# A change to a kernel

A Trainium2 kernel in raw Bass. Each change is traced through the code before it is run; then its result is given, and at the end why.

## The inputs

From the reference program:

~~~python
kernel_name = 'mk_prb_d1_jaxref_r4_4ffff2'
~~~

The reference program's inputs, by name, type and shape:

~~~text
L0_attn_x: float32 [16, 512, 256]
L0_attn_log_lambda: float32 [64]
L0_attn_B_w: float32 [64, 256]
L0_attn_C_w: float32 [256, 64]
L0_attn_D_skip: float32 [256]
L0_attn_ssm_norm_w: float32 [256]
L0_attn_ffn_norm_w: float32 [256]
L0_attn_w1: float32 [688, 256]
L0_attn_w2: float32 [256, 688]
L0_attn_w3: float32 [688, 256]
L0_ffn_gate_w: float32 [32, 256]
L0_ffn_gate_bias: float32 [32]
L0_ffn_w_gate: float32 [32, 128, 256]
L0_ffn_w_up: float32 [32, 128, 256]
L0_ffn_w_down: float32 [32, 256, 128]
L0_ffn_sh_gate: float32 [256, 256]
L0_ffn_sh_up: float32 [256, 256]
L0_ffn_sh_down: float32 [256, 256]
~~~

## The kernel

This version passes the check below. Parts that the changes do not touch are left out, as marked.

~~~python
from contextlib import ExitStack
import concourse.bass as bass
from concourse import mybir
P = 128
F32 = mybir.dt.float32
BF16 = mybir.dt.bfloat16
U32 = mybir.dt.uint32
ALU = mybir.AluOpType
ACT = mybir.ActivationFunctionType
AX_X = mybir.AxisListType.X
ds = bass.ds
D = 256
# ... lines 13 to 16 left out
E = 32
# ... lines 18 to 20 left out
K = 8
INNER = 128
# ... lines 23 to 26 left out
ACCS = 4
ROW = D + 2
WEXP = 3 * D
GT = 4
G = GT * P
def is_(i, n):
    return isinstance(i, int) and i == n
class Steps:
    def __init__(self, eng, sem):
        self.eng, self.sem, self.base, self.n = eng, sem, 0, 0
# ... lines 37 to 39 left out
    def wait(self):
        self.eng.wait_ge(self.sem, self.base + self.n)
    def enter(self, i, per):
        self.start = (self.base, self.n, per)
        self.base, self.n = self.base + self.n + i * per, 0
    def leave(self, count):
        base, n, per = self.start
        assert self.n == per, (self.n, per)
        self.base, self.n = base + n + count * per, 0
def build(nc, x, log_lambda, BT, CT, D_skip, ssm_w, ssm_w_col, ffn_w_col, w13T, w2T, gateT, gate_bias, wexp,
          shguT, shdT, out):
    T = x.shape[0]
    NT = T // P
    GROUPS = T // G
    NTILE = T * K // P + E
    NSLOT = NTILE * P
    PAIRS = NTILE // 2
    RING = 8
# ... lines 58 to 69 stand in the diff
    with ExitStack() as ctx:
        def sb(name, shape, dt=F32):
            return ctx.enter_context(nc.sbuf_tensor(name, shape, dt))
        def sem(name):
            return ctx.enter_context(nc.semaphore(name))
        big = sb("big", [P, E * WEXP])
        xs = big[:, 0:NT * D].rearrange("p (t d) -> p t d", d=D)
# ... lines 77 to 95 left out
        before = sb("before", [P, P], BF16)
        ones_bf = sb("ones_bf", [P, P], BF16)
        codes = sb("codes", [P, NT], U32)
# ... lines 99 to 106 stand in the diff
        pad_starts = sb("pad_starts", [P, E], U32)
        bn6 = sb("bn6", [P, 2, GT, 6])
        mv4 = sb("mv4", [P, 2, GT, 2])
        mv = sb("mv", [P, NT, 2])
        rstd = sb("rstd", [P, NT])
        nmr = sb("nmr", [P, NT])
        rinv = sb("rinv", [P, NT])
        ssz = sb("ssz", [P, GT])
# ... lines 115 to 125 stand in the diff
        bu = take(GT * N_STATE).rearrange("p (t n) -> p t n", n=N_STATE)
# ... lines 127 to 132 stand in the diff
        at_h = at[0]
        h = take(CH * G).rearrange("p (f n) -> p f n", n=G)
        gate = [take(G) for _ in range(2)]
        at_part = at[0]
        part = [take(GT * D).rearrange("p (t d) -> p t d", d=D) for _ in range(2)]
        at[0] = at_h
        a0_xn = [take(GT * D).rearrange("p (t d) -> p t d", d=D) for _ in range(2)]
        a0_xT = [take(DC * G).rearrange("p (c n) -> p c n", c=DC) for _ in range(2)]
        a0_lT = [take(G)[0:E, :] for _ in range(2)]
        assert at[0] <= at_part
        spare = big[:, NT * D + 3 * W:]
# ... lines 144 to 151 stand in the diff
        repl = work
        masked_te, repl_te, sel_te, work_te = (
            a.rearrange("p (t e) -> p t e", e=E) for a in (masked, repl, sel, work))
        scores_te = scores.rearrange("p (t e) -> p t e", e=E)
        hi01, lo01, hi23, lo23 = (work[:, k * NT * NG:(k + 1) * NT * NG] for k in range(4))
        gs, rank, beats = (sel[:, k * NT * NG:(k + 1) * NT * NG] for k in range(3))
# ... lines 158 to 160 left out
        nt_u, full_u = nt_f.bitcast(U32), full_f.bitcast(U32)
        full = flat_meta[:, 7 * E:8 * E]
        den = flat_meta[:, 8 * E:8 * E + NT]
        te_cmp = sel[:, 0:TE_C * E].rearrange("p (c e) -> p c e", e=E)
        te_f = sel[:, TE_C * E:TE_C * E + TE_C]
# ... lines 166 to 186 stand in the diff
        consts_loaded = sem("consts_loaded")
        consts_made = sem("consts_made")
# ... lines 189 to 194 left out
        a0_xn_dve = sem("a0_xn_dve")
# ... lines 196 to 212 left out
        accs_zeroed = sem("accs_zeroed")
# ... lines 214 to 220 left out
        xn_ready = sem("xn_ready")
# ... lines 222 to 232 left out
        zT_ready = sem("zT_ready")
        gu_ready = sem("gu_ready")
        gate_ready = sem("gate_ready")
        h_made = sem("h_made")
# ... lines 237 to 245 stand in the diff
        rT_ready = sem("rT_ready")
        egu_ready = sem("egu_ready")
# ... lines 248 to 252 left out
        ey_act = sem("ey_act")
        ey_dve = sem("ey_dve")
# ... lines 255 to 272 stand in the diff
            for (s, _), v in zip(waits, values):
                eng.wait_ge(s, v)
# ... lines 275 to 288 stand in the diff
            return not isinstance(g, int) or 0 <= g < GROUPS
        def a0_groups(eng, body, step=None, per=0):
            for g in range(-LEAD, 4):
                body(g, g % 4)
            with eng.Fori(1, GROUPS // 4 - 1) as it:
                if step:
                    step.enter(it - 1, per)
                for j in range(4):
                    body(4 * it + j, j)
                if step:
# ... lines 299 to 304 stand in the diff
                body(i)
        def pairs(eng, body):
            for n in range(1, RING):
                body(n, n)
            with eng.Fori(0, PAIRS // RING - 2) as it:
                for q in range(RING):
                    body(RING * it + RING + q, q)
            for q in range(RING):
                body(PAIRS - RING + q, q)
        def store_padding(eng, half, done):
            eng.wait_ge(starts_ready, 1)
            eng.wait_ge(padded, 16)
            with eng.Fori(0, E // 2) as e:
                start = eng.value_load(pad_starts[0:1, ds(e + half * (E // 2), 1)], min_val=0, max_val=NSLOT)
                eng.dma_start(sorted_rows[ds(start, P), :], pad_row[:, :]).then_inc(done, 16)
        @block.sync
        def _(sp):
            def load_x(it):
                for j in range(4):
                    if not is_(it, 0):
                        sp.wait_ge(x_loaded[j], 16 * it)
# ... lines 326 to 329 left out
            for dst, src in ((bT[:, :, :], BT), (ssmw_col[:, :], ssm_w_col),
# ... lines 331 to 339 left out
                sp.dma_start(dst, src).then_inc(consts_loaded, 16)
            with sp.Fori(1, GROUPS // 4) as it:
                load_x(it)
            sp.wait_ge(consts_made, 1)
            sp.dma_start(sorted_rows[T * K:NSLOT, :].rearrange("(t p) w -> p t w", p=P),
# ... lines 345 to 381 stand in the diff
                        sp.wait_ge(ey_stored[q], 32 * it)
                    sp.dma_start(rows[q], sorted_rows[ds((RING * it + q) * 2 * P, 2 * P), :]
                                 .rearrange("(s p) w -> p s w", p=P)).then_inc(rows_loaded[q], 16)
# ... lines 385 to 398 stand in the diff
            step.done(nc.gpsimd.memset(ident[:, :], 0.0))
            step.done(nc.gpsimd.memset(before[:, :], 1.0))
            nc.gpsimd.memset(ones_bf[:, :], 1.0)
            for k in range(K):
# ... lines 403 to 410 left out
            step.wait()
# ... lines 412 to 416 left out
            nc.gpsimd.memset(restart_et[:, :].rearrange("p (e t) -> p e t", t=NT)[:, :, 0:1], 0.0)
            nc.gpsimd.iota(pad_row[:, D:D + 1].bitcast(U32), pattern=[[0, 1]], base=T, channel_multiplier=1
                           ).then_inc(consts_made, 1)
# ... lines 420 to 436 stand in the diff
                    if q >= 2:
                        waits.append((ey_stored[q - 2], 32 * it + 32))
                    elif not is_(it, 0):
                        waits.append((ey_stored[q + RING - 2], 32 * it))
                    apart(pool, *waits)
                    for s in range(2):
                        pool.indirect_dma_start(
                            out=accs[(2 * q + s) % ACCS],
                            out_offset=bass.IndirectOffsetOnAxis(ap=rows[q].bitcast(U32)[:, s, D:D + 1], axis=0),
                            in_=ey[q][:, s, :], in_offset=None, compute_op=ALU.add).then_inc(ey_stored[q], 16)
            first_apart(pool, PAIRS // RING, add_results)
        @block.scalar
        def _(act):
            step = Steps(act, act_step)
# ... lines 451 to 456 left out
            def a0_normalise(g, par):
                apart(act, (nmr_ready, g + 1))
                for t in range(GT // 2, GT):
                    i = g * GT + t
                    last = nc.scalar.activation(a0_xn[par][:, t, :], xs[:, ds(i, 1), :].rearrange("p t d -> p (t d)"),
                                                ACT.Identity, bias=nmr[:, ds(i, 1)], scale=rstd[:, ds(i, 1)])
                last.then_inc(a0_xn_act, 1)
# ... lines 464 to 471 left out
            def a0_keep_logits(g, par):
                act.wait_ge(a0_logits_ready, g + 1)
# ... lines 474 to 487 stand in the diff
            act.wait_ge(ms_x_ready, 1)
            nc.scalar.activation(rinv[:, :], rinv[:, :], ACT.Sqrt, bias=rms_eps[:, :]).then_inc(rms_x_ready, 1)
            a0_keep_logits(GROUPS - 1, 1)
# ... lines 491 to 495 left out
            def rms_z(n):
# ... lines 497 to 500 left out
                step.wait()
                nc.scalar.activation(ssz[:, :], ssz[:, :], ACT.Sqrt, bias=rms_eps[:, :], scale=1.0 / D
                                     ).then_inc(rms_z_ready, 1)
            def zT_copy(n):
# ... lines 505 to 507 left out
                last.then_inc(zT_ready, 1)
            def gate_tile(g, s):
                act.wait_ge(gu_ready, CH * g + s + 1)
                if not is_(g, 0) or s >= 2:
                    act.wait_ge(h_made, CH * g + s - 1)
# ... lines 513 to 526 stand in the diff
                    if not is_(g, 0) or s >= 2:
                        gate_tile(g, s)
                    if more and s == CH - 1:
# ... lines 530 to 543 stand in the diff
            act.wait_ge(consts_loaded, 16 * CONSTS)
            nc.scalar.activation(lam[:, :], loglam[:, :], ACT.Sigmoid).then_inc(lam_ready, 1)
            act.wait_ge(logits_kept, GROUPS)
# ... lines 547 to 564 left out
            def act_pair(n, q):
                e_gate(n, q % 2)
                if not is_(n, PAIRS - 1):
                    rT_copy(n + 1, (q + 1) % 2)
                e_out(n - 1, (q + RING - 1) % RING)
            rT_copy(0, 0)
            e_gate(0, 0)
# ... lines 572 to 584 stand in the diff
            tt, tsc = nc.vector.tensor_tensor, nc.vector.tensor_scalar
            def do(ins):
                step.done(ins)
                step.wait()
            def a0_stats(g, j):
                dve.wait_ge(x_loaded[j], 16 * (g // 4 + 1) if isinstance(g, int) else 4 * (g - j) + 16)
                for t in range(GT):
                    last = nc.vector.bn_stats(bn6[:, j % 2, t, :], xs[:, ds(g * GT + t, 1), :]
                                              .rearrange("p t d -> p (t d)"))
                step.done(last)
                apart(dve, (dve_step, step.base + step.n))
                for t in range(GT):
# ... lines 597 to 606 stand in the diff
                of_g = ds(g * GT, GT)
                dve.wait_ge(std_ready, g + 1)
                do(nc.vector.reciprocal(rstd[:, of_g], rstd[:, of_g]))
                do(nc.vector.scalar_tensor_tensor(nmr[:, of_g], mv[:, of_g, 0], -1.0, rstd[:, of_g],
                                                  ALU.mult, ALU.mult))
# ... lines 612 to 623 stand in the diff
                do(tt(sc.rearrange("p (t e) -> p t e", e=E), scores_te,
                      bias_row[:, :].unsqueeze(1).to_broadcast([P, NT, E]), ALU.add))
                v = [sc.rearrange("p (n j) -> p n j", j=EG)[:, :, j] for j in range(EG)]
                tt(hi01, v[0], v[1], ALU.max)
                tt(lo01, v[0], v[1], ALU.min)
                tt(hi23, v[2], v[3], ALU.max)
                do(tt(lo23, v[2], v[3], ALU.min))
# ... lines 631 to 639 left out
            def r_ranks(s):
                do(tt(beats_tg[:, :, 0:NG - s], gs_tg[:, :, 0:NG - s], gs_tg[:, :, s:NG], ALU.is_ge))
                do(tt(rank_tg[:, :, s:NG], rank_tg[:, :, s:NG], beats_tg[:, :, 0:NG - s], ALU.add))
                do(tt(rank_tg[:, :, 0:NG - s], rank_tg[:, :, 0:NG - s], beats_tg[:, :, 0:NG - s], ALU.subtract))
# ... lines 644 to 647 left out
            def r_top8(s):
                for j in range(2 * GT):
                    last = nc.vector.max(max8[:, s % 2, j, :], masked_te[:, 2 * GT * s + j, :])
                do(last)
                for j in range(2 * GT):
                    t = 2 * GT * s + j
                    last = nc.vector.match_replace(repl_te[:, t, :], max8[:, s % 2, j, :], masked_te[:, t, :], -1e30)
                step.done(last)
            def r_select():
                step.wait()
                tt(sel, repl, masked, ALU.not_equal).then_inc(sel_ready, 1)
# ... lines 659 to 662 left out
            def r_slots(b):
# ... lines 664 to 669 left out
                tt(work[:, r], work[:, r], ps[:, 7, :], ALU.add).then_inc(ranks_used, 1)
            def r_bases():
# ... lines 672 to 683 left out
                tsc(pad_starts[:, :], full, float(P), None, ALU.mult).then_inc(starts_ready, 1)
# ... lines 685 to 696 left out
            def r_tile_experts():
                do(nc.vector.tensor_copy(tile_f[:, :], tile_i[:, :]))
                do(tt(te_cmp, tile_f[:, :].unsqueeze(2).to_broadcast([P, TE_C, E]),
                      endt.unsqueeze(1).to_broadcast([P, TE_C, E]), ALU.is_ge))
                do(nc.vector.tensor_reduce(te_f, te_cmp, AX_X, ALU.add))
                do(tsc(te_f, te_f, float(E - 1), float(WEXP), ALU.min, ALU.mult))
                do(nc.vector.tensor_copy(te_u[:, :], te_f))
                dve.sem_inc(te_ready, 1)
                dve.sem_inc(routing_done, 1)
# ... lines 706 to 717 stand in the diff
                    elif 2 <= s < 6:
                        r_slots(s - 2)
                    elif s == 6:
                        r_bases()
                    elif s == 7:
# ... lines 723 to 729 stand in the diff
                    r_weights()
                    r_weight_sums()
# ... lines 732 to 738 stand in the diff
                   rinv[:, ds(n * GT, GT)].unsqueeze(2).to_broadcast([P, GT, N_STATE]), ALU.mult
                   ).then_inc(bu_scaled, 1)
            def scan(n):
                dve.wait_ge(buT_ready, n + 1)
                nc.vector.tensor_tensor_scan(hs, lam_b, ps[0:N_STATE, 1, :], 0.0, ALU.mult, ALU.add
                                             ).then_inc(hs_ready, 1)
            def make_x1(n, par):
# ... lines 746 to 749 left out
                do(tt(z, z, xn, ALU.add))
                dve.wait_ge(y_ready, n + 1)
                for b in range(2):
                    last = tt(x1[:, 2 * b:2 * b + 2, :], z[:, 2 * b:2 * b + 2, :],
                              ps[:, b, :].rearrange("p (t d) -> p t d", d=D), ALU.add)
# ... lines 755 to 761 stand in the diff
                for t in range(GT):
                    last = tsc(z[:, t, :], x1[:, t, :], rz[:, t:t + 1], None, ALU.mult)
                last.then_inc(z_ready, 1)
            def h_tile(g, s):
# ... lines 766 to 778 stand in the diff
                do(tt(eq_s, eq, slot_te[:, ds(i, 1), :].to_broadcast(shape), ALU.mult))
# ... lines 780 to 803 stand in the diff
                        scan(g + 1)
                    if more and s == 4:
                        make_x1(g + 1, 1 - par)
# ... lines 807 to 814 stand in the diff
            tt(rinv[:, :], rinv[:, :], rstd[:, :], ALU.mult).then_inc(ms_x_ready, 1)
            dve.wait_ge(consts_loaded, 16 * CONSTS)
            for c in range(DC):
                last = tsc(bT[:, c, :], bT[:, c, :], ssmw_col[:, c:c + 1], None, ALU.mult)
            last.then_inc(bT_folded, 1)
            nc.vector.memset(lam_b, 1.0)
            do(tt(skip_w[:, :], skip_w[:, :], ssmw_row[:, :], ALU.mult))
# ... lines 822 to 825 left out
            do(tsc(lam_b, lam_b, lam[:, :], None, ALU.mult))
            scan(0)
            for c in range(DC):
                for m in range(2):
                    last = tsc(w13[:, m, c, :], w13[:, m, c, :], ffnw_col[:, c:c + 1], None, ALU.mult)
            last.then_inc(w13_folded, 1)
# ... lines 832 to 838 stand in the diff
                dve.wait_ge(eg_ready, n + 1)
                tt(eh[par], eg[par], ps[:, 2 + par, :].rearrange("p (s u i) -> p s u i", s=2, u=2)[:, :, 1, :],
                   ALU.mult).then_inc(eh_ready, 1)
            def e_out(n, q):
                dve.wait_ge(ey_ready, n + 1)
                tsc(ey[q][:, 1, :], ps[:, 7, 0:D], rows[q][:, 1, D + 1:D + 2], None, ALU.mult
# ... lines 845 to 848 left out
            def dve_pair(n, q):
                e_hidden(n, q % 2)
                e_out(n - 1, (q + RING - 1) % RING)
                ehT_copy(n, q % 2)
            e_hidden(0, 0)
# ... lines 854 to 873 stand in the diff
            def a0_transpose(g, par):
                pe.wait_ge(a0_xn_dve, g + 1)
                pe.wait_ge(a0_xn_act, g + 1)
                for c in range(DC):
                    for t in range(GT):
                        last = tp(ps[:, 2 * par + c, t * P:(t + 1) * P], a0_xn[par][:, t, c * P:(c + 1) * P],
# ... lines 880 to 902 left out
            def rank_product(b):
                if b == 0:
                    pe.wait_ge(sel_et_ready, 1)
                    pe.wait_ge(part_ready, 1)
# ... lines 907 to 929 left out
            def y_product(n):
                pe.wait_ge(hs_ready, n + 1)
                for t in range(GT):
                    last = mm(ps[:, t // 2, (t % 2) * D:(t % 2 + 1) * D], hs[:, t * P:(t + 1) * P], cT[:, :],
                              start=True, stop=True)
                last.then_inc(y_ready, 1)
            def gu_product(g, s):
                if not is_(g, 0) or s >= 2:
                    pe.wait_ge(h_made, CH * g + s - 1)
                m = f_rows(s)
                src = xT if s < 2 else zT
                w = shgu if s < 2 else w13
                lo = P * (s if s < 2 else s - 2)
# ... lines 943 to 947 left out
            def down_product(g):
                pe.wait_ge(h_made, CH * (g + 1) - 1)
                if not is_(g, 0):
                    pe.wait_ge(part_ready, g)
                for t in range(GT):
                    for s in range(CH):
                        m = f_rows(s)
                        if t == 0 and s == CH - 1:
                            pe.wait_ge(h_made, CH * (g + 1))
# ... lines 957 to 960 left out
            def pe_group(g, par):
                more = not is_(g, GROUPS - 1)
                for s in range(CH):
                    if not is_(g, 0) or s >= 2:
                        gu_product(g, s)
                    if is_(g, 1) and 2 <= s < 6:
                        rank_product(s - 2)
                    if s == 1:
                        pe.wait_ge(zT_ready, g + 1)
                    if more and s == 1:
                        transpose_group(g + 1, xn, xn_ready, xposed)
                    if more and s == 2:
                        bu_product(g + 1)
                    if more and s == 3:
                        bu_transpose(g + 1)
                    if more and s == 4:
                        y_product(g + 1)
                down_product(g)
                if more:
                    transpose_group(g + 1, z, z_ready, zposed)
            transpose_group(0, xn, xn_ready, xposed)
            pe.wait_ge(bT_folded, 1)
            pe.wait_ge(consts_loaded, 16 * CONSTS)
# ... lines 984 to 991 stand in the diff
            def r_transpose(n, q):
                pe.wait_ge(rows_loaded[q], 16 // RING * (n - q) + 16)
                for s in range(2):
                    for c in range(DC):
                        j = 2 * s + c
                        last = tp(ps[:, q % 2, j * P:(j + 1) * P], rows[q][:, s, c * P:(c + 1) * P], ident[:, :])
# ... lines 998 to 1024 left out
            def pe_pair(n, q):
                e_gu(n, q % 2, offsets_of(q % 4 + 2))
                if not is_(n, PAIRS - 1):
                    r_transpose(n + 1, (q + 1) % RING)
                e_down(n - 1, (q + 1) % 2, offsets_of(q % 4 + 1))
                if q % 4 == 3 and not is_(n, PAIRS - 1):
# ... lines 1031 to 1044 stand in the diff
    from concourse.bass_utils import run_bass_kernel_spmd
    a = {k.replace("L0_attn_", "").replace("L0_ffn_", "f_"): np.asarray(v) for k, v in inputs.items()}
    def split(m):
        return m.reshape(-1, P, m.shape[1]).transpose(1, 0, 2)
    gu = np.concatenate([a["f_w_gate"], a["f_w_up"]], axis=1).transpose(2, 0, 1)
    gu = gu.reshape(DC, P, E, 2 * INNER).transpose(1, 2, 0, 3).reshape(P, E, DC * 2 * INNER)
    wexp = np.concatenate([gu, a["f_w_down"].transpose(2, 0, 1)], axis=2).reshape(P, E * WEXP)
# ... lines 1052 to 1076 left out
~~~

## The check

Each version is built for the chip and then run in the instruction-level simulator with its race detector on. The run must end, and the outputs must be finite and agree with the reference within bounds. A version can fail by a data race, a semaphore race, a deadlock, NaN or inf, wrong values, a read of memory that it has not written, or a refusal by the build. The simulator fills memory that was never written with NaN and refuses most reads of bytes that still belong to an earlier tile.

## Change 1, to the kernel above

~~~diff
--- before.py
+++ after.py
@@ -58,12 +58,16 @@
     CH = FT + SHARED // P
     TE_C = -(-NTILE // P)
     W = NT * E
+    MAIN = GROUPS - 3
     FIRST = 2
-    BATCH = 5
+    BATCH = 6
     LAST = FIRST + NT // BATCH
+    CHUNK = 5
     FW = 2 * D
-    FN = T * D // (P * FW)
-    assert LAST == GROUPS - 2 and GROUPS == 16 and PAIRS % RING == 0 and NT % 4 == 0
+    UT = P * FW // D
+    UNITS = MAIN * G // UT
+    assert LAST == MAIN - 1 and GROUPS == 16 and BATCH % 2 == 0 and PAIRS % RING == 0 and RING == CH
+    assert all(CHUNK * (g - 1) <= min(BATCH * (g - 1), GT * (g + 2)) for g in range(FIRST, LAST + 1))
     sorted_rows = nc.dram_tensor("sorted_rows", [NSLOT + P, ROW], F32).ap()
     accs = [nc.dram_tensor(f"acc{a}", [T + P, D], F32).ap() for a in range(ACCS)]
     tile_expert_dram = nc.dram_tensor("tile_expert_dram", [P * TE_C], U32).ap()
@@ -99,8 +103,9 @@
         order_c = sb("order_c", [P, K])
         ln_eps = sb("ln_eps", [P, 1])
         rms_eps = sb("rms_eps", [P, 1])
-        stage = sb("stage", [P, K, ROW])
-        stage_idx = sb("stage_idx", [P, K], U32)
+        stages = [sb(f"stage{j}", [P, K, ROW]) for j in range(2)]
+        stage_idx = [sb(f"stage_idx{j}", [P, K], U32) for j in range(2)]
+        x_tail = sb("x_tail", [P, GT, D])
         meta = sb("meta", [P, 3, K // 2, E])
         eq, eq_w, eq_s = (meta[:, j, :, :] for j in range(3))
         pad_row = sb("pad_row", [P, ROW])
@@ -115,11 +120,12 @@
         rz = sb("rz", [P, GT])
         te_u = sb("te_u", [P, TE_C], U32)
         te_row = sb("te_row", [1, P * TE_C], U32)
-        arena = sb("arena", [P, 13824])
+        ARENA = 13568
+        arena = sb("arena", [P, ARENA])
         at = [0]
         def take(n):
             at[0] += n
-            assert at[0] <= 13824
+            assert at[0] <= ARENA
             return arena[:, at[0] - n:at[0]]
         xn = take(GT * D).rearrange("p (t d) -> p t d", d=D)
         xT = take(DC * G).rearrange("p (c n) -> p c n", c=DC)
@@ -127,6 +133,7 @@
         hs = take(G)[0:N_STATE, :]
         lam_b = take(G)[0:N_STATE, :]
         x1 = take(GT * D).rearrange("p (t d) -> p t d", d=D)
+        at_z = at[0]
         z = take(GT * D).rearrange("p (t d) -> p t d", d=D)
         at_zT = at[0]
         zT = take(DC * G).rearrange("p (c n) -> p c n", c=DC)
@@ -144,8 +151,8 @@
         sel_et = spare[:, 0:W // 2].bitcast(BF16)
         restart_te = spare[:, W // 2:W].bitcast(BF16)
         restart_et = sb("restart_et", [P, 512], BF16)
-        work = stage[:, :, :].rearrange("p k w -> p (k w)")[:, 0:W]
-        sel = sb("sel", [P, W])[:, :]
+        flat_stages = [st[:, :, :].rearrange("p k w -> p (k w)") for st in stages]
+        work, sel = (st[:, 0:W] for st in flat_stages)
         logits, masked = tables[:, 0, :], tables[:, 0, :]
         scores = tables[:, 1, :]
         sc = tables[:, 2, :]
@@ -166,21 +173,29 @@
         tile_i = sb("tile_i", [P, TE_C], U32)
         tile_f = sb("tile_f", [P, TE_C])
         max8 = sb("max8", [P, 2, GT * 2, K])
+        rows = [st[:, 2 * ROW * j:2 * ROW * (j + 1)].rearrange("p (s w) -> p s w", w=ROW)
+                for st in flat_stages for j in range(RING // 2)]
         at[0] = 0
-        rows = [take(2 * ROW).rearrange("p (s w) -> p s w", w=ROW) for _ in range(RING)]
+        eg = [take(2 * INNER).rearrange("p (s i) -> p s i", i=INNER) for _ in range(2)]
+        eh = [take(2 * INNER).rearrange("p (s i) -> p s i", i=INNER) for _ in range(2)]
+        assert at[0] <= GT * D
+        at[0] = at_z
         rT = [take(2 * D) for _ in range(2)]
         assert at[0] <= at_zT
-        at[0] = at_zT
-        eg = [take(2 * INNER).rearrange("p (s i) -> p s i", i=INNER) for _ in range(2)]
-        eh = [take(2 * INNER).rearrange("p (s i) -> p s i", i=INNER) for _ in range(2)]
-        assert at[0] <= at_h
         at[0] = at_h
+        ey = [take(2 * D).rearrange("p (s d) -> p s d", d=D) for _ in range(RING)]
         ehT = [take(2 * P) for _ in range(2)]
-        ey = [take(2 * D).rearrange("p (s d) -> p s d", d=D) for _ in range(RING)]
         assert at[0] <= at_part
-        at[0] = 0
-        f_in = [[big[:, (ACCS * q + a) * FW:(ACCS * q + a + 1) * FW] for a in range(ACCS)] for q in range(4)]
-        f_out = [take(FW) for _ in range(4)]
+        at_big = [0]
+        def take_big(n):
+            at_big[0] += n
+            return big[:, at_big[0] - n:at_big[0]]
+        f_in = [[take_big(FW) for _ in range(ACCS)] for _ in range(4)]
+        f_out = [take_big(FW) for _ in range(4)]
+        f_tail = [[take_big(GT * D).rearrange("p (t d) -> p t d", d=D) for _ in range(ACCS)]
+                  for _ in range(MAIN, GROUPS)]
+        x_last = take_big(GT * D).rearrange("p (t d) -> p t d", d=D)
+        assert at_big[0] <= E * WEXP
         ps = ctx.enter_context(nc.psum_tensor("ps", [P, 8, 512], F32))
         x_loaded = [sem(f"x_loaded{j}") for j in range(4)]
         router_loaded = sem("router_loaded")
@@ -237,9 +252,11 @@
         down_ready = sem("down_ready")
         part_ready = sem("part_ready")
         part_stored = [sem(f"part_stored{j}") for j in range(2)]
-        stage_x = [sem(f"stage_x{j}") for j in range(2)]
-        stage_meta = [sem(f"stage_meta{j}") for j in range(2)]
-        scattered = [sem(f"scattered{j}") for j in range(2)]
+        stage_x = [sem(f"stage_x{j}") for j in range(4)]
+        stage_meta = [sem(f"stage_meta{j}") for j in range(4)]
+        scattered = [sem(f"scattered{j}") for j in range(4)]
+        x_tail_loaded = sem("x_tail_loaded")
+        x_last_loaded = sem("x_last_loaded")
         wexp_loaded = sem("wexp_loaded")
         rows_loaded = [sem(f"rows_loaded{j}") for j in range(RING)]
         rposed = sem("rposed")
@@ -255,18 +272,26 @@
         ey_stored = [sem(f"ey_stored{j}") for j in range(RING)]
         f_loaded = [sem(f"f_loaded{j}") for j in range(4)]
         f_summed = [sem(f"f_summed{j}") for j in range(4)]
+        f_tail_loaded = [sem(f"f_tail_loaded{g}") for g in range(MAIN, GROUPS)]
         f_stored = [sem(f"f_stored{j}") for j in range(4)]
         block = ctx.enter_context(nc.Block())
         CONSTS = 13
         def f_rows(s):
             return P if s < CH - 1 else D_FF - (FT - 1) * P
-        HALVES = {0: [0], 1: [1], 3: [2], 4: [3], 5: [4], 6: [5], 7: [6]}
-        LATE_HALVES = [7, 8, 9]
+        HALVES = {s: [s] for s in range(CH)}
+        LATE_HALVES = range(CH, 2 * BATCH)
         def staged(g, halves):
             if isinstance(g, int) and not FIRST <= g <= LAST:
                 return []
-            return [((g - FIRST) * BATCH + i // 2, i % 2) for i in halves
+            return [((g - FIRST) * BATCH + i // 2, i // 2 % 2, i % 2) for i in halves
                     if not is_(g, LAST) or i // 2 < NT % BATCH]
+        F_STEPS = {MAIN: [2, 3, 5, 6, 7, CH, CH, CH], MAIN + 1: [*range(CH), CH], MAIN + 2: [*range(CH), CH]}
+        assert sum(map(len, F_STEPS.values())) == UNITS
+        def f_steps(g, s):
+            if not isinstance(g, int) or g < MAIN:
+                return []
+            first = sum(len(F_STEPS[k]) for k in range(MAIN, g))
+            return [first + i for i, at_s in enumerate(F_STEPS[g]) if at_s == s]
         def apart(eng, *waits):
             values = [v if isinstance(v, int) else eng.to_reg(v) for _, v in waits]
             eng.wait_ge(consts_made, 1)
@@ -275,14 +300,14 @@
         def groups(eng, body, step=None, per=0):
             for g in range(3):
                 body(g, g % 2)
-            with eng.Fori(0, (GROUPS - 6) // 2) as it:
+            with eng.Fori(0, (MAIN - 5) // 2) as it:
                 if step:
                     step.enter(it, per)
                 for j in range(2):
                     body(2 * it + 3 + j, 1 - j)
                 if step:
-                    step.leave((GROUPS - 6) // 2)
-            for g in range(GROUPS - 3, GROUPS):
+                    step.leave((MAIN - 5) // 2)
+            for g in range(MAIN - 2, MAIN):
                 body(g, g % 2)
         LEAD = 3
         def exists(g):
@@ -299,6 +324,10 @@
                     step.leave(GROUPS // 4 - 2)
             for g in range(GROUPS - 4, GROUPS):
                 body(g, g % 4)
+        def x_of(g):
+            if is_(g, GROUPS - 2):
+                return x_tail[:, :, :]
+            return x_last if is_(g, GROUPS - 1) else xs[:, ds(g * GT, GT), :]
         def first_apart(eng, count, body):
             body(0)
             with eng.Fori(1, count) as i:
@@ -345,37 +374,47 @@
                          pad_row[:, :].unsqueeze(1).to_broadcast([P, E, ROW])).then_inc(padded, 16)
             for acc in accs:
                 sp.dma_start(acc[T:, :], pad_row[:, 0:D]).then_inc(accs_zeroed, 16)
+            def zero_acc(a, g):
+                sp.dma_start(accs[a][ds(g * G, G), :].rearrange("(t p) d -> p t d", p=P),
+                             pad_row[:, 0:D].unsqueeze(1).to_broadcast([P, GT, D])).then_inc(accs_zeroed, 16)
             def zero_accs(g):
                 for a in range(1, ACCS):
                     sp.wait_ge(h_made, CH * g + 2 * a)
-                    sp.dma_start(accs[a][ds(g * G, G), :].rearrange("(t p) d -> p t d", p=P),
-                                 pad_row[:, 0:D].unsqueeze(1).to_broadcast([P, GT, D])).then_inc(accs_zeroed, 16)
+                    zero_acc(a, g)
+                if isinstance(g, int) and g < GROUPS - MAIN:
+                    for a in range(ACCS):
+                        zero_acc(a, MAIN + g)
             def turn_tile_experts():
                 sp.wait_ge(te_ready, 1)
                 sp.dma_start(tile_expert_dram.rearrange("(p c) -> p c", c=TE_C), te_u[:, :]).then_inc(te_stored, 16)
                 sp.wait_ge(te_stored, 16)
                 sp.dma_start(te_row[:, :], tile_expert_dram.rearrange("(a n) -> a n", a=1)).then_inc(te_loaded, 16)
+            def load_wexp(lo, hi):
+                sp.dma_start(big[:, lo:hi], wexp[:, lo:hi]).then_inc(wexp_loaded, 16)
             def store_part(g, par):
                 zero_accs(g)
                 if is_(g, 1):
                     store_padding(sp, 0, padded)
+                if is_(g, LAST):
+                    sp.wait_ge(stage_x[3], NT // 2)
+                    sp.wait_ge(stage_meta[3], NT // 2)
+                    load_wexp((LAST - FIRST) * CHUNK * D, NT * D + 3 * W)
                 sp.wait_ge(part_ready, g + 1)
                 sp.dma_start(accs[0][ds(g * G, G), :].rearrange("(t p) d -> p t d", p=P), part[par]
                              ).then_inc(part_stored[par], 16)
                 if is_(g, 1):
                     turn_tile_experts()
-                if is_(g, LAST):
-                    sp.wait_ge(stage_x[1], NT)
-                    lo = (LAST - FIRST) * BATCH * D
-                    sp.dma_start(big[:, lo:], wexp[:, lo:]).then_inc(wexp_loaded, 16)
-                elif not isinstance(g, int) or FIRST <= g < LAST:
-                    sp.wait_ge(stage_x[1], BATCH * (g + (1 - FIRST)))
-                    sp.dma_start(big[:, ds((g - FIRST) * BATCH * D, BATCH * D)],
-                                 wexp[:, ds((g - FIRST) * BATCH * D, BATCH * D)]).then_inc(wexp_loaded, 16)
+                if is_(g, 2):
+                    load_wexp(NT * D + 3 * W, E * WEXP)
+                if not isinstance(g, int) or FIRST <= g < LAST:
+                    sp.wait_ge(stage_x[3], BATCH // 2 * (g - 1))
+                    at = (g - FIRST) * CHUNK * D
+                    sp.dma_start(big[:, ds(at, CHUNK * D)], wexp[:, ds(at, CHUNK * D)]).then_inc(wexp_loaded, 16)
             groups(sp, store_part)
-            sp.wait_ge(scattered[0], 16 * (K // 2) * NT)
-            sp.wait_ge(scattered[1], 16 * (K // 2) * NT)
-            sp.wait_ge(h_made, CH * GROUPS)
+            sp.dma_start(x_tail[:, :, :], x[(GROUPS - 2) * G:(GROUPS - 1) * G, :].rearrange("(t p) d -> p t d", p=P)
+                         ).then_inc(x_tail_loaded, 16)
+            for j in range(4):
+                sp.wait_ge(scattered[j], 16 * (K // 2) * (NT // 2))
             def load_rows(it):
                 for q in range(RING):
                     if not is_(it, 0):
@@ -385,14 +424,37 @@
             first_apart(sp, PAIRS // RING, load_rows)
             for q in range(RING):
                 sp.wait_ge(ey_stored[q], 32 * (PAIRS // RING))
-            def load_sums(it):
-                for q in range(4):
-                    if not is_(it, 0):
-                        sp.wait_ge(f_summed[q], it)
-                    for a in range(ACCS):
-                        sp.dma_start(f_in[q][a], accs[a][ds((4 * it + q) * (T // FN), T // FN), :]
-                                     .rearrange("(p k) d -> p (k d)", p=P)).then_inc(f_loaded[q], 16)
-            first_apart(sp, FN // 4, load_sums)
+            def load_sums(u):
+                for a in range(ACCS):
+                    sp.dma_start(f_in[u % 4][a], accs[a][u * UT:(u + 1) * UT, :].rearrange("(p k) d -> p (k d)", p=P)
+                                 ).then_inc(f_loaded[u % 4], 16)
+            def load_tail_sums(g):
+                for a in range(ACCS):
+                    sp.dma_start(f_tail[g - MAIN][a], accs[a][g * G:(g + 1) * G, :]
+                                 .rearrange("(t p) d -> p t d", p=P)).then_inc(f_tail_loaded[g - MAIN], 16)
+            def store_sums(u):
+                sp.wait_ge(f_summed[u % 4], u // 4 + 1)
+                sp.dma_start(out[u * UT:(u + 1) * UT, :].rearrange("(p k) d -> p (k d)", p=P), f_out[u % 4]
+                             ).then_inc(f_stored[u % 4], 16)
+                if u + 4 < UNITS:
+                    load_sums(u + 4)
+            for u in range(4):
+                load_sums(u)
+            sp.dma_start(x_last, x[(GROUPS - 1) * G:, :].rearrange("(t p) d -> p t d", p=P)
+                         ).then_inc(x_last_loaded, 16)
+            for g in range(MAIN, GROUPS):
+                for s in range(CH + 1):
+                    if s == 4:
+                        load_tail_sums(g)
+                    for u in f_steps(g, s):
+                        store_sums(u)
+                sp.wait_ge(part_ready, g + 1)
+                sp.dma_start(out[g * G:(g + 1) * G, :].rearrange("(t p) d -> p t d", p=P), part[g % 2]
+                             ).then_inc(part_stored[g % 2], 16)
+            for q in range(4):
+                sp.wait_ge(f_stored[q], 16 * len(range(q, UNITS, 4)))
+            for par in range(2):
+                sp.wait_ge(part_stored[par], 16 * GROUPS // 2)
         @block.gpsimd
         def _(pool):
             step = Steps(pool, pool_step)
@@ -420,17 +482,19 @@
             store_padding(pool, 1, padded_by_pool)
             pool.wait_ge(padded_by_pool, 16 * (E // 2))
             pool.wait_ge(padded, 16 * (E // 2 + 1))
-            def scatter_tile(i):
-                for half in range(2):
-                    apart(pool, (stage_x[half], i + 1), (stage_meta[half], i + 1))
+            def scatter_tiles(it):
+                for j in range(4):
+                    par, half = divmod(j, 2)
+                    apart(pool, (stage_x[j], it + 1), (stage_meta[j], it + 1))
                     for k in range(K // 2 * half, K // 2 * (half + 1)):
                         pool.indirect_dma_start(
-                            out=sorted_rows, out_offset=bass.IndirectOffsetOnAxis(ap=stage_idx[:, k:k + 1], axis=0),
-                            in_=stage[:, k, :], in_offset=None).then_inc(scattered[half], 16)
-            first_apart(pool, NT, scatter_tile)
-            pool.wait_ge(accs_zeroed, 16 * (ACCS + (ACCS - 1) * GROUPS))
-            pool.wait_ge(part_stored[0], 16 * GROUPS // 2)
-            pool.wait_ge(part_stored[1], 16 * GROUPS // 2)
+                            out=sorted_rows,
+                            out_offset=bass.IndirectOffsetOnAxis(ap=stage_idx[par][:, k:k + 1], axis=0),
+                            in_=stages[par][:, k, :], in_offset=None).then_inc(scattered[j], 16)
+            first_apart(pool, NT // 2, scatter_tiles)
+            pool.wait_ge(accs_zeroed, 16 * (ACCS + (ACCS - 1) * MAIN + ACCS * (GROUPS - MAIN)))
+            for par in range(2):
+                pool.wait_ge(part_stored[par], 16 * len(range(par, MAIN, 2)))
             def add_results(it):
                 for q in range(RING):
                     waits = [(ey_act, RING * it + (q + 1)), (ey_dve, RING * it + (q + 1))]
@@ -474,14 +538,14 @@
                 nc.scalar.activation(logits[:, ds(g * GT * E, GT * E)], ps[:, 6 + par, 0:GT * E], ACT.Copy
                                      ).then_inc(logits_kept, 1)
             def act_a0(g, j):
+                if exists(g + 2):
+                    a0_normalise(g + 2, j % 2)
                 if exists(g + 1):
                     a0_copy(g + 1, (j + 1) % 2)
                 if exists(g + 3):
                     a0_std(g + 3)
                 if exists(g):
                     a0_copy_products(g, j % 2)
-                if exists(g + 2):
-                    a0_normalise(g + 2, j % 2)
                 if exists(g - 1):
                     a0_keep_logits(g - 1, (j + 1) % 2)
             a0_groups(act, act_a0)
@@ -513,14 +577,15 @@
                 m = f_rows(s)
                 nc.scalar.activation(gate[s % 2][0:m, :], ps[0:m, 2 + 2 * (s % 2), :], ACT.Silu
                                      ).then_inc(gate_ready, 1)
-            def stage_half(i, half):
-                if is_(i, 0):
+            def stage_half(i, par, half):
+                if isinstance(i, int) and i < 2:
                     act.wait_ge(routing_done, 1)
                 else:
-                    apart(act, (scattered[half], 16 * (K // 2) * i))
-                nc.scalar.activation(stage[:, K // 2 * half:K // 2 * (half + 1), 0:D],
+                    apart(act, (scattered[2 * par + half], 8 * K * (i - par)))
+                nc.scalar.activation(stages[par][:, K // 2 * half:K // 2 * (half + 1), 0:D],
                                      xs[:, ds(i, 1), :].to_broadcast([P, K // 2, D]), ACT.Identity,
-                                     bias=nmr[:, ds(i, 1)], scale=rstd[:, ds(i, 1)]).then_inc(stage_x[half], 1)
+                                     bias=nmr[:, ds(i, 1)], scale=rstd[:, ds(i, 1)]
+                                     ).then_inc(stage_x[2 * par + half], 1)
             def act_group(g, par):
                 more = not is_(g, GROUPS - 1)
                 for s in range(CH):
@@ -530,14 +595,14 @@
                         rms_z(g + 1)
                     if more and s == 1:
                         xT_copy(g + 1)
-                    for i, half in staged(g, HALVES.get(s, [])):
-                        stage_half(i, half)
+                    for tile_half in staged(g, HALVES[s]):
+                        stage_half(*tile_half)
                     if is_(g, 1) and s == 0:
                         act.wait_ge(sel_ready, 1)
                         nc.scalar.activation(sel_et.rearrange("p (e t) -> p t e", t=NT), sel_te, ACT.Copy
                                              ).then_inc(sel_et_ready, 1)
-                for i, half in staged(g, LATE_HALVES):
-                    stage_half(i, half)
+                for tile_half in staged(g, LATE_HALVES):
+                    stage_half(*tile_half)
                 if more:
                     zT_copy(g + 1)
             xT_copy(0)
@@ -572,13 +637,8 @@
             rT_copy(1, 1)
             pairs(act, act_pair)
             e_out(PAIRS - 1, RING - 1)
-            with act.Fori(0, FN // 4) as it:
-                for q in range(4):
-                    act.wait_ge(f_summed[q], it + 1)
-                    act.dma_start(out[ds((4 * it + q) * (T // FN), T // FN), :].rearrange("(p k) d -> p (k d)", p=P),
-                                  f_out[q]).then_inc(f_stored[q], 16)
-            for q in range(4):
-                act.wait_ge(f_stored[q], 16 * (FN // 4))
+            for g in range(MAIN, GROUPS):
+                act_group(g, g % 2)
         @block.vector
         def _(dve):
             step = Steps(dve, dve_step)
@@ -597,10 +657,10 @@
                     last = nc.vector.bn_aggr(mv4[:, j % 2, t, :], bn6[:, j % 2, t, :])
                 do(last)
                 nc.vector.tensor_copy(mv[:, ds(g * GT, GT), :], mv4[:, j % 2, :, :]).then_inc(var_ready, 1)
-            def normalise(dst, g, tiles):
+            def normalise(dst, src, g, tiles):
                 for t in range(tiles):
                     i = g * GT + t
-                    last = tsc(dst[:, t, :], xs[:, ds(i, 1), :].rearrange("p t d -> p (t d)"),
+                    last = tsc(dst[:, t, :], src[:, t, :],
                                rstd[:, ds(i, 1)], nmr[:, ds(i, 1)], ALU.mult, ALU.add)
                 return last
             def a0_normalise(g, par):
@@ -612,12 +672,12 @@
                 dve.sem_inc(nmr_ready, 1)
                 if not isinstance(g, int) or g >= 2:
                     dve.wait_ge(a0_xposed, g - 1)
-                normalise(a0_xn[par], g, GT // 2).then_inc(a0_xn_dve, 1)
+                normalise(a0_xn[par], xs[:, of_g, :], g, GT // 2).then_inc(a0_xn_dve, 1)
             def dve_a0(g, j):
+                if exists(g + 2):
+                    a0_normalise(g + 2, j % 2)
                 if exists(g + 3):
                     a0_stats(g + 3, (j + 3) % 4)
-                if exists(g + 2):
-                    a0_normalise(g + 2, j % 2)
             a0_groups(dve, dve_a0, step, 16)
             def r_pairs():
                 dve.wait_ge(scores_ready, 1)
@@ -706,12 +766,20 @@
             def route(g, s):
                 if is_(g, 0):
                     if s == 0:
+                        r_pairs()
+                    elif s == 1:
                         r_groups()
-                    elif s < CH - 1:
-                        r_ranks(s)
+                    elif s < 5:
+                        r_ranks(s - 1)
+                    elif s == 5:
+                        r_ranks(4)
+                        r_ranks(5)
+                    elif s == 6:
+                        r_ranks(6)
+                        r_ranks(7)
                     else:
-                        r_ranks(s)
                         r_mask()
+                        r_top8(0)
                 elif is_(g, 1):
                     if s == 1:
                         r_order()
@@ -723,7 +791,7 @@
                         r_slot_table()
             def route_late(g):
                 if is_(g, 0):
-                    for s in range(NT // (2 * GT)):
+                    for s in range(1, NT // (2 * GT)):
                         r_top8(s)
                     r_select()
                 elif is_(g, 1):
@@ -732,7 +800,7 @@
                     r_weight_table()
                     r_tile_experts()
             def a1_norm(n):
-                normalise(xn, n, GT).then_inc(xn_ready, 1)
+                normalise(xn, x_of(n), n, GT).then_inc(xn_ready, 1)
             def bu_scale(n):
                 dve.wait_ge(bu_ready, n + 1)
                 tt(bu, ps[:, 0, 0:GT * N_STATE].rearrange("p (t n) -> p t n", n=N_STATE),
@@ -755,7 +823,7 @@
                 last.then_inc(x1_ready, 1)
                 dve.wait_ge(x1_ready, n + 1)
                 dve.wait_ge(part_stored[par], 8 * (n - par))
-                tt(part[par], xs[:, ds(n * GT, GT), :], x1, ALU.add)
+                tt(part[par], x_of(n), x1, ALU.add)
             def make_z(n):
                 dve.wait_ge(rms_z_ready, n + 1)
                 do(nc.vector.reciprocal(rz[:, :], ssz[:, :]))
@@ -766,13 +834,14 @@
                 m = f_rows(s)
                 dve.wait_ge(gate_ready, CH * g + s + 1)
                 tt(h[0:m, s, :], gate[s % 2][0:m, :], ps[0:m, 3 + 2 * (s % 2), :], ALU.mult).then_inc(h_made, 1)
-            def stage_meta_half(i, half):
+            def stage_meta_half(i, par, half):
                 ks = slice(K // 2 * half, K // 2 * (half + 1))
                 shape = [P, K // 2, E]
-                if is_(i, 0):
+                stage = stages[par]
+                if isinstance(i, int) and i < 2:
                     dve.wait_ge(routing_done, 1)
                 else:
-                    dve.wait_ge(scattered[half], 16 * (K // 2) * i)
+                    dve.wait_ge(scattered[2 * par + half], 8 * K * (i - par))
                 do(tt(eq, order_te[:, ds(i, 1), :].to_broadcast(shape),
                       order_c[:, ks].unsqueeze(2).to_broadcast(shape), ALU.is_equal))
                 tt(eq_w, eq, weight_te[:, ds(i, 1), :].to_broadcast(shape), ALU.mult)
@@ -780,24 +849,47 @@
                 nc.vector.tensor_reduce(stage[:, ks, D + 1], eq_w, AX_X, ALU.add)
                 nc.vector.tensor_copy(stage[:, ks, D].bitcast(U32), codes[:, ds(i, 1)].to_broadcast([P, K // 2]))
                 with nc.allow_low_precision(reason="one term of each sum isn't zero, an integer below 2**24"):
-                    nc.vector.tensor_reduce(stage_idx[:, ks], eq_s, AX_X, ALU.add
-                                            ).then_inc(stage_meta[half], 1)
+                    nc.vector.tensor_reduce(stage_idx[par][:, ks], eq_s, AX_X, ALU.add
+                                            ).then_inc(stage_meta[2 * par + half], 1)
             def finish_part(g, par):
                 dve.wait_ge(down_ready, g + 1)
                 for b in range(2):
                     last = tt(part[par][:, 2 * b:2 * b + 2, :], part[par][:, 2 * b:2 * b + 2, :],
                               ps[:, 6 + b, :].rearrange("p (t d) -> p t d", d=D), ALU.add)
                 last.then_inc(part_ready, 1)
+            def sum_accs(u):
+                y = f_in[u % 4]
+                dve.wait_ge(f_loaded[u % 4], 16 * ACCS * (u // 4 + 1))
+                tt(y[0], y[0], y[1], ALU.add)
+                do(tt(y[2], y[2], y[3], ALU.add))
+                if u >= 4:
+                    dve.wait_ge(f_stored[u % 4], 16 * (u // 4))
+                tt(f_out[u % 4], y[0], y[2], ALU.add).then_inc(f_summed[u % 4], 1)
+            def sum_tail_accs(g):
+                y = f_tail[g - MAIN]
+                dve.wait_ge(f_tail_loaded[g - MAIN], 16 * ACCS)
+                tt(y[0], y[0], y[1], ALU.add)
+                do(tt(y[2], y[2], y[3], ALU.add))
+                do(tt(y[0], y[0], y[2], ALU.add))
+                do(tt(part[g % 2], part[g % 2], y[0], ALU.add))
             def dve_group(g, par):
                 more = not is_(g, GROUPS - 1)
+                if is_(g, MAIN):
+                    dve.wait_ge(x_tail_loaded, 16)
+                if is_(g, MAIN + 1):
+                    dve.wait_ge(x_last_loaded, 16)
                 if more:
                     a1_norm(g + 1)
                 for s in range(CH):
+                    if is_(g, MAIN):
+                        dve.wait_ge(ey_stored[s], 32 * (PAIRS // RING))
                     if not is_(g, 0) or s >= 2:
                         h_tile(g, s)
                     route(g, s)
-                    for i, half in staged(g, HALVES.get(s, [])):
-                        stage_meta_half(i, half)
+                    for tile_half in staged(g, HALVES[s]):
+                        stage_meta_half(*tile_half)
+                    for u in f_steps(g, s):
+                        sum_accs(u)
                     if more and s == 2:
                         bu_scale(g + 1)
                     if more and s == 3:
@@ -807,8 +899,12 @@
                 if more:
                     make_z(g + 1)
                 route_late(g)
-                for i, half in staged(g, LATE_HALVES):
-                    stage_meta_half(i, half)
+                for tile_half in staged(g, LATE_HALVES):
+                    stage_meta_half(*tile_half)
+                for u in f_steps(g, CH):
+                    sum_accs(u)
+                if isinstance(g, int) and g >= MAIN:
+                    sum_tail_accs(g)
                 finish_part(g, par)
             a1_norm(0)
             do(tt(rinv[:, :], mv[:, :, 1], rstd[:, :], ALU.mult))
@@ -832,7 +928,6 @@
             make_x1(0, 0)
             h_tile(0, 0)
             h_tile(0, 1)
-            r_pairs()
             make_z(0)
             groups(dve, dve_group, step, 2 * (4 * BATCH + 3))
             def e_hidden(n, par):
@@ -854,20 +949,8 @@
             ehT_copy(0, 0)
             pairs(dve, dve_pair)
             e_out(PAIRS - 1, RING - 1)
-            def sum_accs(it):
-                for q in range(4):
-                    y = f_in[q]
-                    dve.wait_ge(f_loaded[q], 16 * ACCS * (it + 1))
-                    tt(y[0], y[0], y[1], ALU.add)
-                    do(tt(y[2], y[2], y[3], ALU.add))
-                    if not is_(it, 0):
-                        dve.wait_ge(f_stored[q], 16 * it)
-                    tt(f_out[q], y[0], y[2], ALU.add).then_inc(f_summed[q], 1)
-            sum_accs(0)
-            with dve.Fori(1, FN // 4) as it:
-                step.enter(it - 1, 4)
-                sum_accs(it)
-                step.leave(FN // 4 - 1)
+            for g in range(MAIN, GROUPS):
+                dve_group(g, g % 2)
         @block.tensor
         def _(pe):
             mm, tp = nc.tensor.matmul, nc.tensor.transpose
@@ -984,8 +1067,8 @@
             bu_product(0)
             gu_product(0, 0)
             bu_transpose(0)
+            y_product(0)
             gu_product(0, 1)
-            y_product(0)
             pe.wait_ge(w13_folded, 1)
             transpose_group(0, z, z_ready, zposed)
             groups(pe, pe_group)
@@ -1031,14 +1114,17 @@
                     load_offsets(n + 1, 0)
                 e_transpose(n, q % 2)
             pe.wait_ge(te_loaded, 16)
+            pe.wait_ge(zT_ready, MAIN + 1)
             r_transpose(0, 0)
-            pe.wait_ge(wexp_loaded, 16 * (LAST - FIRST + 1))
+            pe.wait_ge(wexp_loaded, 16 * (LAST - FIRST + 2))
             load_offsets(0, 1)
             e_gu(0, 0, offsets_of(2))
             r_transpose(1, 1)
             e_transpose(0, 0)
             pairs(pe, pe_pair)
             e_down(PAIRS - 1, 1, offsets_of(5))
+            for g in range(MAIN, GROUPS):
+                pe_group(g, g % 2)
 def kernel(**inputs):
     import numpy as np
     import concourse.bacc as bacc
~~~

### Trace

1. Hunks in order.
   - Constants: `MAIN = GROUPS - 3`, `BATCH = 6`, `CHUNK = 5`, `UT`, `UNITS`, new asserts.
   - `stage` becomes `stages[0..1]`, `stage_idx` is doubled, `x_tail` is added; arena 13824 to 13568 floats.
   - `work` and `sel` alias the two stages. `rows` moves from the arena into the stages, `eg`/`eh` onto `xn`, `rT` onto `z`, `ey` onto `h` and `ehT` onto `gate`; `f_out`, `f_tail`, `x_last` go into `big` after `f_in`.
   - `stage_x`, `stage_meta`, `scattered` grow to four semaphores each; tail semaphores are added.
   - `staged` returns (tile, par, half). `groups` runs 13 groups. `x_of` picks the x source.
   - Sync queue: zeroing of accs 13..15, a split wexp load, final sums interleaved with tail groups, stores to `out`.
   - Pool: `scatter_tiles` handles two tiles per trip.
   - Scalar: a0 order changed, `stage_half` by parity, tail groups after the experts. Vector: the same, `route` shifted, `sum_accs`, `sum_tail_accs`. Tensor: y_product(0) moved, zT wait, tail groups.

2. Constants. The `xn`/loop code uses GROUPS = 16 and G = 512, so T = 8192, NT = 64, NTILE = 544, PAIRS = 272, W = 2048. MAIN = 13 and LAST = 2 + 64//6 = 12 = MAIN-1. CHUNK test at g = 12: 55 <= min(66, 56) holds. UT = 256, UNITS = 26, and F_STEPS holds 8+9+9 = 26. CH must equal RING = 8; its terms are in left-out lines. `groups`: 0..2, then four trips of two (3..10), then 11 and 12.

3. Arena: 1024+1024+4*N_STATE+512+512+1024+1024+1024+4096+1024+2048 = 13312 + 4*N_STATE. With N_STATE = 64 that is exactly 13568. N_STATE is in left-out lines, so the assertion cannot be settled. The SBUF change is about +16 (stage against sel) + 8 + 1024 - 256 floats, about 3.1 KiB; the total cannot be formed.

4. Overlays. `rows`: 4 * 516 = 2064 = K*ROW per stage, fits. `eg`+`eh` = 1024 = GT*D. `rT` = 1024 fits z. `ey`+`ehT` = 4608 within h and gate (5120). Could group 13's data, prepared during group 12, be destroyed by the experts? What must survive is xT, zT and part[1]; none is overlaid. The z region is taken by `rT` only after `pe.wait_ge(zT_ready, MAIN + 1)` precedes `r_transpose(0, 0)`, so z has been consumed.

5. wexp over xs. At g = 12, `load_wexp((LAST - FIRST) * CHUNK * D, NT * D + 3 * W)` starts at tile 50, ahead of the part_ready wait. Is tile 52..55 still needed for group 13? make_x1(13) runs at s == 4, while the last stage_meta half (tile 63, half 1) runs at s == 7 on the same engine, and `sp.wait_ge(stage_meta[3], NT // 2)` waits for that. Groups 14 and 15 read `x_tail` and `x_last`. Closed.

6. accs_zeroed: ACCS pads, 3*13 from main groups, 4*3 for groups 13..15; the pool waits for that sum. part_stored per parity at MAIN = 13: 7 and 6 stores, matching `len(range(par, MAIN, 2))`.

7. a0 order. Scalar `a0_normalise(g + 2)` now comes first. Its nmr needs std of g+2, sent by `a0_std(g + 3)` one iteration earlier. Its buffer was read by the transpose of group g, and the preceding iteration's `a0_copy(g)` stands ahead of it; the copy's wait lies in left-out lines.

8. Staging handshake, with numbers. Pool, per trip `it` and j = 2*par + half:
   `apart(pool, (stage_x[j], it + 1), (stage_meta[j], it + 1))`, then `for k in range(K // 2 * half, K // 2 * (half + 1))` with `.then_inc(scattered[j], 16)`.
   K = 8, so that is 4 DMAs and 4 * 16 = 64 on `scattered[j]` per tile. Tile i = 2*it + par.
   - After tile 0: scattered[0] = scattered[1] = 64.
   - After tile 1: scattered[2] = scattered[3] = 64.
   - At the end: 32 tiles per parity, 64 * 32 = 2048. The sync wait `16 * (K // 2) * (NT // 2)` = 2048 agrees.

9. What does the staging side wait for? Scalar: `apart(act, (scattered[2 * par + half], 8 * K * (i - par)))`. Vector: `dve.wait_ge(scattered[2 * par + half], 8 * K * (i - par))`. The factor is 8 * 8 = 64 per unit of (i - par), and i - par advances by 2 per tile of one parity.
   - i = 0, 1: the `i < 2` branch waits only on routing_done.
   - i = 2, par 0, half 0: the wait is for 64 * 2 = 128. Earlier tiles of this parity: only tile 0, giving 64.
   - Middle, i = 32: the wait is 2048; 16 earlier tiles give 1024.
   - Last, i = 62: the wait is 3968; the sum over the whole run is only 2048.
   Could another increment supply the difference? The printed code increments `scattered[j]` only in `scatter_tiles`; the former part_stored analogue, `8 * (n - par)`, is right because one DMA of 16 serves each group, while here four serve each half.

10. Can tile 2's own scatter lift it? Pool at it = 1, j = 0 needs stage_x[0] >= 2 and stage_meta[0] >= 2. Both come only from staging tile 2 half 0, which stands behind the wait for 128. `scattered[0]` rests at 64. The vector engine at group 2, s == 4 (HALVES[4] = [4], tile 2, half 0) and the scalar engine both stop. The pool waits on them; the tensor engine soon lacks h_made; the sync queue stops on h_made in zero_accs(2). That is a cycle on every schedule: group 2 is one of the statically unrolled groups.

11. Remaining places. DVE steps per loop trip: a half has two `do` calls, 12 halves give 24 = 4*BATCH, so 2*(4*BATCH+3) stays consistent. `sel` on stages[1] is consumed by r_tile_experts before routing_done, and both i = 0 and i = 1 wait for that. r_pairs moves to group 0, s == 0, still ahead of r_groups. y_product(0) before gu_product(0, 1) needs hs_ready, which scan(0) gives without gu.

12. Weighing. The arena assertion and the SBUF total remain unsettled by the printed lines, with a consistent N_STATE = 64 available. The `scattered` wait is certain: 128 is demanded where 64 can arrive, in group 2, on both staging engines. Ahead of that point no unordered access was found. The forecast is that the run hangs at the staging of tile 2.

Verdict before the run: it deadlocks (chance of passing: 3 in 100).

### Result

The version deadlocked.

~~~text
DeadlockException: Deadlock detected!
simulate(): machine quiescent with 33 timeline(s) still parked — deadlock:
  core 0 I-1533: parked on SemWait { wait: SyncWait { sync_type: semaphore, id: 167, ant_name: Some("scattered0"), wait_mode: sem_ge_imm, wait_value: Some(128), wait_reg: None }, receive_overhead_ns: 8 }
  core 0 I-216: parked on SemWait { wait: SyncWait { sync_type: semaphore, id: 154, ant_name: Some("h_made"), wait_mode: sem_ge_imm, wait_value: Some(22), wait_reg: None }, receive_overhead_ns: 0 }
  core 0 I-3422: parked on SemWait { wait: SyncWait { sync_type: semaphore, id: 167, ant_name: Some("scattered0"), wait_mode: sem_ge_imm, wait_value: Some(128), wait_reg: None }, receive_overhead_ns: 7 }
[cut]
~~~

## Trying a fix

Steps 9 and 10 found this fault: I-1533 and I-3422 both await scattered0 at 128, where tile 0 gives 64. I-216 awaits h_made 22, the a = 3 wait in group 2, as a consequence. The list is cut. Both staging waits need factor 4 * K, 32 per tile index.

~~~diff
--- before.py
+++ after.py
@@ -582,5 +582,5 @@
                     act.wait_ge(routing_done, 1)
                 else:
-                    apart(act, (scattered[2 * par + half], 8 * K * (i - par)))
+                    apart(act, (scattered[2 * par + half], 4 * K * (i - par)))
                 nc.scalar.activation(stages[par][:, K // 2 * half:K // 2 * (half + 1), 0:D],
                                      xs[:, ds(i, 1), :].to_broadcast([P, K // 2, D]), ACT.Identity,
@@ -842,5 +842,5 @@
                     dve.wait_ge(routing_done, 1)
                 else:
-                    dve.wait_ge(scattered[2 * par + half], 8 * K * (i - par))
+                    dve.wait_ge(scattered[2 * par + half], 4 * K * (i - par))
                 do(tt(eq, order_te[:, ds(i, 1), :].to_broadcast(shape),
                       order_c[:, ks].unsqueeze(2).to_broadcast(shape), ALU.is_equal))
~~~

Tile 2 now waits for 64, tile 32 for 1024 and tile 62 for 1984, exactly what the earlier tiles of that parity supply. A stage half is still rewritten only after its four scatters have landed. The patch adds no space or steps. The remaining risk lies in code the deadlock hid: the weight load over xs, the rows overlays and the three tail groups. Their printed handshakes agree, so passing is the likelier outcome. Chance of passing: 85 in 100.

The patched version passed the check.

The run confirms that both staging waits can now be met and that nothing the deadlock hid fails the check; the patched version was not run on a chip. The patch cures the fault and gives up nothing of the change; no other printed place has the slip. The try calls I-216 "the a = 3 wait in group 2", and `pe.wait_ge(h_made, CH * g + s - 1)` at g = 2, s = 7 asks for 22 too, so the value alone leaves the queue open.

## Why change 1 failed

Where each buffer has its own semaphore, a reuse wait may ask for no more than the earlier uses of the same buffer supply, here K // 2 DMAs of 16 for each earlier tile of that parity; this is the arithmetic of the code. Before the change one semaphore per half counted every tile, and `16 * (K // 2) * i` was the exact total. The Trainium skill's DMA page agrees that a DMA raises its semaphore by 16 on completion, so a chip would hang too (not run).

The trace in hindsight. The forecast was right. Steps 9 and 10 decided it, and both hold. Step 10 also foresaw the sync queue and the tensor engine held behind h_made; the value of the printed wait on that semaphore fits either of them.

Step 3 took N_STATE = 64 as a guess, from a left-out line. Since the version was built and simulated, `assert at[0] <= ARENA` held, and 13312 + 4 * N_STATE fits 13568. The SBUF total fitted as well. Step 2's CH = 8 is borne out by the assert `RING == CH`. Step 7 rested on a left-out wait in `a0_copy`; the patched version keeps that order and passed.

To carry over. When a change splits one buffer into two by parity and gives each its own semaphore, recount the increments per tile of one parity against the factor in the reuse wait, at the first index that takes the wait.
